# A change to a kernel

A Trainium2 kernel in raw Bass. Each change is traced through the code before it is run; then its result is given, and at the end why.

## The inputs

From the reference program:

~~~python
kernel_name = 'mk_xattn_ffn_d1_seqx_r2_2f3fee'
~~~

The reference program's inputs, by name, type and shape:

~~~text
x: float32 [8, 1024, 512]
ctx_1024: float32 [8, 1024, 512]
L0_xattn_igate_w: float32 [8, 1536]
L0_xattn_igate_b: float32 [8]
L0_xattn_fgate_w: float32 [8, 1536]
L0_xattn_fgate_b: float32 [8]
L0_xattn_norm_w: float32 [512]
L0_ffn_w_gate: float32 [1408, 512]
L0_ffn_w_up: float32 [1408, 512]
L0_ffn_w_down: float32 [512, 1408]
~~~

## The kernel

This version passes the check below. Parts that the changes do not touch are left out, as marked.

~~~python
from contextlib import ExitStack
import numpy as np
import concourse.bass as bass
from concourse import mybir
ALU = mybir.AluOpType
ACT = mybir.ActivationFunctionType
AX = mybir.AxisListType
F32 = mybir.dt.float32
F16 = mybir.dt.float16
BF16 = mybir.dt.bfloat16
I32 = mybir.dt.int32
P = 128
BLOCK = 16
EPS_NORM = 1e-5
EPS_BACKEND = 1e-6
TIE = 1.0 + 2.0 ** -22
# ... lines 17 to 19 left out
XS = 2.0 ** 8
NEGINF = -1.0e30
EXP_LN = "natural_log_exp_and_others"
class Tile:
    def __init__(self, first):
        self.first = first
    slot = property(lambda self: self.first % 8)
    parity = property(lambda self: self.first % 2)
    p = property(lambda self: self.first % 4)
    chunk = property(lambda self: self.first // 4)
    def live(self, total):
        return 0 <= self.first < total
    def at_start(self, n):
        return self.first == n
    def has(self, back):
        return self.first >= back
    def back(self, d):
        return Tile(self.first - d)
    def done(self, back=0, k=1):
        return k * (self.first - back + 1)
    def of(self, k, i):
        return k * self.first + i + 1
    def dma(self, ring, back=0):
        return 16 * ((self.first - back) // ring + 1)
    def pairs(self, back=0):
        return (self.first - back) // 2 + 1
    def quads(self, back=0):
        return (self.first - back) // 4 + 1
    def quads_of(self, k, i, back=0):
        return k * ((self.first - back) // 4) + i + 1
def mlstm_fp4_ffn(nc, x, ctx_in, ig_w, ig_b, fg_w, fg_b, norm_w, w_gate, w_up, w_down, out):
    B, S, E = x.shape
    NH = ig_w.shape[0]
    DH = E // NH
    I = w_gate.shape[0]
    NT = B * S // P
    EC = E // P
    IC = I // P
    HC = NH // 2
    DA = DH + 1
    S2 = P // 2
    GR = 8 * NH
    QR = 4 * NH
    XB, HB = E // BLOCK, I // BLOCK
    PIECES = [(n, min(512, I - n)) for n in range(0, I, 512)]
    NP = len(PIECES)
    assert DH == 64 and E == 512 and B == 8 and I % P == 0 and NP == 3
    max_dram = nc.dram_tensor("max_dram", [NT // 4, GR * S2], F32, kind="Internal").ap()
    xh_dram = nc.dram_tensor("xh_dram", [2, P, E], F32, kind="Internal").ap()
    warp_dram = nc.dram_tensor("warp_dram", [NT // 4, 3 * QR * S2], F32, kind="Internal").ap()
    def tokens(dram, t):
        return dram[2 * t.p:2 * t.p + 2, t.chunk * S2:(t.chunk + 1) * S2, :]
    with ExitStack() as stack:
        def sb(name, shape, dt=F32):
            return stack.enter_context(nc.sbuf_tensor(name, shape, dt))
        def sem(name):
            return stack.enter_context(nc.semaphore(name))
        bank = [stack.enter_context(nc.psum_tensor(f"bank{i}", [P, 512], F32)) for i in range(8)]
# ... lines 78 to 84 stand in the diff
        wgT = [sb(f"wgT{s}", [P, EC, I], F16) for s in "hl"]
        wuT = [sb(f"wuT{s}", [P, EC, I], F16) for s in "hl"]
        wdT = [sb(f"wdT{s}", [P, IC, E], F16) for s in "hl"]
        wfix = sb("wfix", [P, 3])
        xb = sb("xb", [P, E])
# ... lines 90 to 94 left out
        cT = sb("cT", [P, 8, 2, EC, S2])
        gpart = sb("gpart", [P, 2, S2])
        f_abs = sb("f_abs", [GR, S2]); f_exp = sb("f_exp", [GR, S2]); f_log = sb("f_log", [GR, S2]); f_neg = sb("f_neg", [GR, S2])
        ig = sb("ig", [GR, S2])
        F = sb("F", [GR, S2])
        mw = sb("mw", [GR, 2, S2])
        mc = sb("mc", [GR, 2])
        rows = sb("rows", [P, 2, S2])
        cols = sb("cols", [P, 2, 4, QR])
        cn = sb("cn", [P, E])
        mb_D = sb("mb_D", [P, 2, NH, S2])
        mb = mb_D[:, 0]
        D = mb_D[:, 1].rearrange("p (r c) s -> p r c s", r=2)
        wb = sb("wb", [P, 2, HC, S2])
        xw = sb("xw", [P, 2, HC, S2])
        vc = [sb(f"vc{i}", [P, NH, DA]) for i in range(2)]
        vk = sb("vk", [P, NH, DA])
        St = [sb(f"St{i}", [P, 2, HC, DA]) for i in range(4)]
# ... lines 113 to 118 left out
        xn = sb("xn", [P, E]); xz = sb("xz", [P, E], BF16)
        xqs = sb("xqs", [P, 2, E], F16)
        xam = sb("xam", [P, XB]); xs = sb("xs", [P, XB]); xt = sb("xt", [P, XB]); xi = sb("xi", [P, XB])
        xqT = [sb(f"xqT{i}", [P, 2 * EC, P], F16) for i in range(2)]
        stage = sb("stage", [P, EC * I])
        hb = stage[:, 0:I]
# ... lines 125 to 131 left out
        ham = sb("ham", [P, HB])
        hs = sb("hs", [P, HB]); ht = sb("ht", [P, HB]); hinv = sb("hinv", [P, HB]); hs2 = sb("hs2", [P, HB])
        hm = sb("hm", [P, 1]); hpw = sb("hpw", [P, 1]); hr = sb("hr", [P, 1]); osc = sb("osc", [P, 1])
        ob = [sb(f"ob{i}", [P, E]) for i in range(2)]
        GB = 512 // BLOCK
        NG = IC
        WL = (6, 2)
# ... lines 139 to 168 left out
        def blocks(ap):
            return ap.rearrange("p (b k) -> p b k", k=BLOCK)
        def per_block(ap):
            return ap.unsqueeze(2).broadcast_to([ap.shape[0], ap.shape[1], BLOCK])
        def per_head(ap, n):
            return ap.unsqueeze(2).broadcast_to([ap.shape[0], ap.shape[1], n])
        def col(kind, t):
            b = NH * (t.slot % 4)
            return cols[:, t.slot // 4, kind, b:b + NH]
        def pair(t, n):
            b = 2 * ((t.parity * NP + n) % 2)
            return bank[b], bank[b + 1]
        def gates(t):
            bank = R2 if t.first < 8 else DOWN
            return bank[:, 0:P], bank[:, 2 * P:2 * P + S2], bank[0:GR, 2 * P + S2:3 * P]
        RT = R2[:, 3 * P:4 * P]
# ... lines 185 to 190 stand in the diff
            elif t.first < 2:
                bk = bank[3][:, P:P + HC * DA]
            elif t.first < 4:
                bk = R0[:, 0:HC * DA]
            else:
                bk = pair(t.back(2), 1)[0][:, 0:HC * DA]
            return bk.rearrange("p (c d) -> p c d", d=DA)
        S_ = {n: sem("s_" + n) for n in (
            "fill", "const", "g_in", "g_sum", "gT_ps", "gT", "pick", "zero",
            "w_am", "w_wm", "w_row", "w_top", "w_all", "w_pw", "w_ws", "w_wi", "w_xn", "w_zb", "w_z", "w_t", "w_q", "w_qs", "w_tr", "w_hi", "w_lo",
            "x_in", "c_in", "cn_in", "mb_in", "wb_in", "max_out", "warp_out",
            "ln1", "ln1_rs", "ln1_nb", "xh", "x_T", "c_T", "xT", "cT", "cz_in", "xh_out", "xz_in",
            "gate_mm", "gpart", "pick_mm", "gr", "f", "gate", "warp",
            "row34", "mc", "row_T", "cols",
            "D", "mask", "xw", "vc", "vk", "qk", "u_old", "u", "st_mm", "St_old", "St", "sq", "un",
# ... lines 206 to 221 left out
        T = [Tile(n) for n in range(NT)]
# ... lines 223 to 234 left out
        def sp_stored(e, t):
            e.wait_ge(S_["out"], t.done())
            for b in range(2):
                e.dma_start(tokens(out, t)[b], ob[t.parity][HALF[b], :]).then_inc(s_stored[t.parity], 16)
# ... lines 239 to 346 left out
        def sp_g_in(e):
            e.wait_ge(S_["fill"], 5)
            for k, (w, bias) in enumerate(((ig_w, ig_b), (fg_w, fg_b))):
                for par in range(2):
                    at = slice(NH * k + HC * par, NH * k + HC * (par + 1))
# ... lines 352 to 357 left out
        def sp_turn(e, u):
# ... lines 359 to 362 left out
            t5 = Tile(u - 5)
# ... lines 364 to 415 left out
        def pe_gu(e, t, n):
# ... lines 417 to 419 left out
            n0, width = PIECES[n]
# ... lines 421 to 431 left out
            for c in range(EC):
# ... lines 433 to 435 left out
                first, last = c == 0, c == EC - 1
# ... lines 437 to 478 left out
        def pe_gate_mm(e, t):
            if t.slot % 4 == 3:
# ... lines 481 to 490 left out
                for c in range(EC):
                    for part in range(2):
                        for b in range(2):
                            for two in range(2):
                                at = 32 * (2 * b + two)
# ... lines 496 to 608 left out
        def pe_turn(e, u):
            t1 = Tile(u - 1)
            t5 = Tile(u - 5)
# ... lines 612 to 631 left out
            if t5.live(NT):
                pe_qk(e, t5)
# ... lines 634 to 642 left out
            pe_gu(e, T[1], 1); pe_qk(e, T[3]); pe_gu(e, T[1], 2); pe_row_T(e, T[7]); pe_x_T(e, T[8]); pe_c_T(e, T[8]); pe_down(e, T[0], 0); pe_u(e, T[3])
            pe_down(e, T[0], 1); pe_st_mm(e, T[3]); pe_down(e, T[0], 2); pe_qk(e, T[4])
        @block.tensor
        def _(e):
# ... lines 647 to 653 stand in the diff
            bias = col(0, t)
            for par in range(2):
                for c in range(HC):
                    h = par * HC + c
                    i = e.activation(D[:, par, c, :], mb[:, h, :], ACT.Exp, bias=bias[:, h:h + 1], scale=-1.0)
            i.then_inc(S_["D"], 1)
        def act_cols(e, t):
            if t.slot % 4 == 3:
                half = t.slot // 4
                e.wait_ge(S_["row_T"], t.quads())
                if t.has(8):
                    e.wait_ge(S_["vk"], t.done(8))
                    e.wait_ge(S_["nrm"], t.back(8).of(4, 0))
                for k in range(2):
                    e.copy(cols[HALF[k], half, 0:2, :], RT[HALF[0], :].rearrange("s (n k r) -> s k n r", n=2, k=2)[:, k])
                    e.activation(cols[HALF[k], half, 3, :], RT[HALF[1], GR + QR * k:GR + QR * (k + 1)], ACT.Exp)
                for par in range(2):
                    for b in range(2):
                        k = par ^ b
# ... lines 673 to 678 stand in the diff
        def act_sq2(e, t):
            e.wait_ge(S_["nm2"], t.done())
            if t.has(1):
                e.wait_ge(S_["sq2"], t.of(2, -2))
            e.activation(junk2[:, :], x1[t.slot % 4][:, :], ACT.Square, bias=nm2[:, :], accum_out=ss2[:, 0:1]).then_inc(S_["sq2"], 1)
        def act_x1c(e, t):
            if t.at_start(0):
# ... lines 686 to 690 left out
            e.activation(xn[:, :], x1[t.slot % 4][:, :], ACT.Identity, bias=nm2[:, :]).then_inc(S_["x1c"], 1)
        def act_var2(e, t):
            e.wait_ge(S_["sq2"], t.of(2, 0))
            if t.has(1):
                e.wait_ge(S_["sd2"], t.done(1))
            e.activation(ss2[:, 1:2], ss2[:, 0:1], ACT.Copy, bias=EPS_NORM * XS ** -2, scale=XS ** -2 / E).then_inc(S_["sq2"], 1)
        def act_h_hi(e, t, n):
            n0, w = PIECES[n]
# ... lines 699 to 701 left out
            e.copy(hqs[n][:, 0, :], hx[:, n0:n0 + w]).then_inc(s_h_hi[n], 1)
        def act_silu(e, t, n):
            n0, w = PIECES[n]
            if t.at_start(0):
                e.wait_ge(S_["w_pw"], 8)
                e.wait_ge(S_["w_lo"], 2 * NG + (2 * I + n0 + w - 1) // 512 + 1)
# ... lines 708 to 710 left out
            e.activation(sl[:, n0:n0 + w], pair(t, n)[0][:, 0:w], ACT.Silu, scale=wfix[:, 0:1]).then_inc(s_silu[n], 1)
        def act_xz(e, t):
            e.wait_ge(S_["xn"], t.done())
            if t.has(1):
                e.wait_ge(S_["x_q"], t.done(1))
            e.activation(xz[:, :], xn[:, :], ACT.Abs, scale=FP4_ONE).then_inc(S_["xz"], 1)
# ... lines 717 to 722 left out
        def act_cT(e, t):
# ... lines 724 to 726 left out
            e.copy(cT[:, t.slot, :, :, :].rearrange("p b c s -> p c b s"), R1[:, :].rearrange("p (c b s) -> p c b s", c=EC, b=2)).then_inc(S_["cT"], 1)
        def act_x_hi(e, t):
# ... lines 729 to 734 left out
            e.copy(xqs[:, 0, :], xn[:, :]).then_inc(S_["x_hi"], 1)
        def act_gpart(e, t):
            if t.slot % 4 == 3:
# ... lines 738 to 742 left out
                e.wait_ge(S_["gate_mm"], t.quads())
                if t.has(4):
                    e.wait_ge(S_["pick_mm"], t.quads(4))
                e.activation(gpart[:, :, :].rearrange("p t s -> p (t s)"), gates(t)[0], ACT.Identity, bias=gbias[:, :]).then_inc(S_["gpart"], 1)
        def act_ln1_sum(e, t):
            if t.has(4):
                e.wait_ge(S_["x_in"], 64 + 32 * (t.first - 3))
            else:
                e.wait_ge(s_x1_in[t.first] if t.first < 2 else S_["x_in"], 32 if t.first < 2 else 64)
# ... lines 752 to 806 left out
        def act_hz(e, t, n):
# ... lines 808 to 810 left out
            n0, w = PIECES[n]
# ... lines 812 to 834 left out
        def act_sq(e, t):
# ... lines 836 to 841 left out
            e.activation(sq[:, :, :], uc[:, :, 0:DH], ACT.Square, scale=DH ** -0.5).then_inc(S_["sq"], 1)
# ... lines 843 to 845 left out
        def act_w_z(e, m, b):
# ... lines 847 to 852 left out
            if not in_psum(n):
                e.activation(wz[n % 4], group(m, b), ACT.Abs, scale=FP4_ONE).then_inc(S_["w_z"], 1)
                return
            e.activation(wz[n % 4], group(m, b), ACT.Abs, scale=FP4_ONE).then_inc(S_["w_zb"], 1)
# ... lines 857 to 867 left out
        def act_turn(e, u):
# ... lines 869 to 872 left out
            t5 = Tile(u - 5)
# ... lines 874 to 901 left out
            if tn.live(NT):
                act_ln1_sum(e, tn)
            if t9.live(NT):
                act_hz(e, t9, 2)
# ... lines 906 to 911 stand in the diff
                act_xz(e, t7)
            if t1.live(NT):
                act_f_abs(e, t1)
                act_f_neg(e, t1)
# ... lines 916 to 920 left out
            if t1.live(NT):
                act_ig(e, t1)
            if t8.live(NT):
                act_silu(e, t8, 1)
# ... lines 925 to 930 stand in the diff
                act_sq(e, t6)
            if t7.live(NT):
                act_x_hi(e, t7)
            if t8.live(NT):
# ... lines 935 to 938 left out
            if t5.live(NT):
                act_D(e, t5)
# ... lines 941 to 977 left out
            turns(e, act_turn, END)
            act_end(e)
        def pool_sch(e, t):
            e.wait_ge(S_["ve"], t.done())
# ... lines 982 to 994 stand in the diff
            last = wb[:, :, :, S2 - 1].unsqueeze(3).broadcast_to([P, 2, HC, DA])
            e.tensor_tensor(St[t.p][:, :, :, :], St[t.p][:, :, :, :], last, ALU.mult).then_inc(S_["St_old"], 1)
        def pool_h_qs(e, t, n):
            n0, w = PIECES[n]
            e.wait_ge(s_h_q[n], t.done())
            e.wait_ge(S_["hs2"], t.done())
            e.tensor_tensor(blocks(hx[:, n0:n0 + w]), blocks(hx[:, n0:n0 + w]),
                            per_block(hs2[:, n0 // BLOCK:(n0 + w) // BLOCK]), ALU.mult).then_inc(s_h_qs[n], 1)
        def pool_rs2(e, t):
            e.wait_ge(S_["sq2"], t.of(2, 1))
            if t.has(1):
                e.wait_ge(S_["xs"], t.done(1))
                e.wait_ge(S_["sd2"], t.done(1))
            e.tensor_tensor(rs2[:, :], ss2[:, 1:2], mhalf[:, 0:1], ALU.pow).then_inc(S_["rs2"], 1)
        def pool_vc(e, t):
            if t.at_start(0):
                e.wait_ge(S_["zero"], 1)
            e.wait_ge(S_["cn_in"], t.of(64, 63))
            e.wait_ge(S_["cols"], t.quads())
            if t.has(2):
                e.wait_ge(S_["u"], t.done(2))
            e.tensor_tensor(vc[t.parity][:, :, 0:DH].rearrange("p (c r) d -> p r c d", r=2),
                            cn[:, :].rearrange("p (c r d) -> p r c d", r=2, d=DH),
                            per_head(col(1, t), DH).rearrange("p (r c) d -> p r c d", r=2), ALU.subtract).then_inc(S_["vc"], 1)
        def pool_vk(e, t):
            e.wait_ge(S_["vc"], t.done())
            if t.has(1):
                e.wait_ge(S_["st_mm"], t.done(1))
            e.tensor_tensor(vk[:, :, :].rearrange("p (c r) d -> p r c d", r=2), vc[t.parity][:, :, :].rearrange("p (c r) d -> p r c d", r=2),
                            per_head(col(3, t), DA).rearrange("p (r c) d -> p r c d", r=2), ALU.mult).then_inc(S_["vk"], 1)
        def pool_xw(e, t):
            e.wait_ge(S_["wb_in"], t.of(32, 31))
            e.wait_ge(S_["xT"], t.done())
            if t.has(1):
                e.wait_ge(S_["u"], t.done(1))
            e.tensor_tensor(xw[:, :, :, :], xT[:, t.slot, :, :].rearrange("p c (b s) -> p b c s", b=2), wb[:, :, :, :], ALU.mult).then_inc(S_["xw"], 1)
        def pool_x_qs(e, t):
            e.wait_ge(S_["x_q"], t.done())
            e.wait_ge(S_["xs"], t.done())
            e.tensor_tensor(blocks(xn[:, :]), blocks(xn[:, :]), per_block(xs[:, :]), ALU.mult).then_inc(S_["x_qs"], 1)
        def pool_ln1_rs(e, t):
            e.wait_ge(S_["ln1"], t.of(4, 3))
            if t.has(1):
                e.wait_ge(S_["xh"], t.done(1))
            e.tensor_tensor(rs1[:, :], ss1[:, 2:3], mhalf[:, 0:1], ALU.pow).then_inc(S_["ln1_rs"], 1)
        def pool_ln1_nb(e, t):
            e.wait_ge(S_["ln1_rs"], t.done())
            e.tensor_tensor(nb1[:, :], nm1[:, :], rs1[:, :], ALU.mult).then_inc(S_["ln1_nb"], 1)
        def pool_hx(e, t, n):
            n0, w = PIECES[n]
            e.wait_ge(S_["hinv"], t.of(1, n) if final(t) else t.done())
            if t.has(1):
                e.wait_ge(s_h_lo[n], t.done(1))
            e.tensor_tensor(blocks(hx[:, n0:n0 + w]), blocks(hb[:, n0:n0 + w]),
                            per_block(hinv[:, n0 // BLOCK:(n0 + w) // BLOCK]), ALU.mult).then_inc(s_hx[n], 1)
        def pool_un(e, t):
            if t.at_start(0):
                e.wait_ge(S_["g_in"], 16 * 13)
                e.wait_ge(S_["xh"], T[3].done())
            e.wait_ge(s_uc[0], t.done())
            e.wait_ge(s_uc[1], t.done())
            if t.has(1):
                e.wait_ge(S_["x1"], t.done(1))
            e.tensor_tensor(un[:, :, :], uc[:, :, 0:DH], nw[:, :, :], ALU.mult).then_inc(S_["un"], 1)
        def pool_fill(e):
            e.memset(g_xc, 0.0).then_inc(S_["fill"], 1)
            e.memset(g_v, 0.0).then_inc(S_["fill"], 1)
            e.memset(gbias[:, :], 0.0).then_inc(S_["fill"], 1)
            e.wait_ge(S_["fill"], 1)
            for par in range(2):
                means = g_xc[:, E:2 * E].rearrange("m (c r d) -> m r c d", r=2, d=DH)[:, par]
                e.affine_select(out=means, in_=means, compare_op=ALU.not_equal, fill=1.0 / DH, base=-2 * NH - HC * par,
                                pattern=[[-1, HC], [0, DH]], channel_multiplier=1).then_inc(S_["fill"], 1)
            e.memset(mhalf[:, :], -0.5).then_inc(S_["const"], 1)
            e.memset(ident[:, :], 0.0)
            e.memset(ones[:, :], 1.0).then_inc(S_["fill"], 1)
# ... lines 1071 to 1076 stand in the diff
            for c in range(4):
                e.wait_ge(S_["pick"], 2 + c)
                e.affine_select(out=spot[c // 2][c % 2], in_=spot[c // 2][c % 2], compare_op=ALU.not_equal, fill=1.0, base=-32 * c,
                                pattern=[[-1, 3 * NH]], channel_multiplier=1).then_inc(S_["pick"], 1)
            e.wait_ge(S_["pick"], 6)
            for k in range(2):
                for b in range(2):
                    for two in range(2):
                        for par in range(2):
                            to = pick[:, k, :].rearrange("p (q k n r c) -> p q k n r c", q=3, k=2, n=4, r=2)
                            e.tensor_scalar(to[:, :, par ^ b, 2 * two + k, par, :],
                                            spot[b][two].rearrange("p (q r c) -> p q r c", q=3, r=2)[:, :, par, :], 1.0, None, ALU.mult).then_inc(S_["pick"], 1)
        def pool_zero(e):
            for i in range(4):
                e.memset(St[i][:, :, :, :], 0.0)
            for i in range(2):
                e.memset(vc[i][:, :, DH:DA], 1.0)
            e.memset(mc[:, :], NEGINF).then_inc(S_["zero"], 1)
        def pool_w_xn(e, m, b):
            e.wait_ge(S_["w_wi"], 2 * len(PARTS) * m + 2 * (1 if b < PARTS[0][1] else 2))
            e.tensor_tensor(blocks(group(m, b)), blocks(group(m, b)), per_block(wi[:, b * GB:(b + 1) * GB]), ALU.mult).then_inc(S_["w_xn"], 1)
        def pool_w_qs(e, m, b):
            e.wait_ge(S_["w_q"], m * NG + b + 1)
            e.wait_ge(S_["w_ws"], m + 1)
# ... lines 1101 to 1118 stand in the diff
            if t6.live(NT):
                pool_vc(e, t6)
            if t9.live(NT):
                pool_h_qs(e, t9, 1)
            if t6.live(NT):
# ... lines 1124 to 1134 stand in the diff
            if tn.live(NT):
                pool_ln1_rs(e, tn)
                pool_ln1_nb(e, tn)
            if t8.live(NT):
                pool_hx(e, t8, 1)
        def pool_start(e):
            pool_pick(e); pool_fill(e); pool_zero(e); pool_w_xn(e, 0, 0); pool_w_xn(e, 0, 1); pool_ln1_rs(e, T[0]); pool_ln1_nb(e, T[0]); pool_w_xn(e, 0, 2)
            pool_w_xn(e, 0, 3); pool_ln1_rs(e, T[1]); pool_ln1_nb(e, T[1]); pool_w_xn(e, 0, 4); pool_w_xn(e, 0, 5); pool_ln1_rs(e, T[2]); pool_w_qs(e, 0, 0)
            pool_w_xn(e, 0, 6); pool_w_qs(e, 0, 1); pool_w_xn(e, 0, 7); pool_ln1_nb(e, T[2]); pool_w_qs(e, 0, 2); pool_w_qs(e, 0, 3); pool_w_xn(e, 0, 8)
# ... lines 1144 to 1162 stand in the diff
            pool_hx(e, z, 1); pool_h_qs(e, z, 0); pool_h_qs(e, z, 1); pool_hx(e, z, 2); pool_h_qs(e, z, 2)
        @block.gpsimd
        def _(e):
            pool_start(e)
            turns(e, pool_turn, END)
            pool_end(e)
        def dve_out(e, t):
            e.wait_ge(s_down[2], t.done())
            e.wait_ge(S_["osc"], t.done())
            if t.has(2):
                e.wait_ge(s_stored[t.parity], 2 * t.dma(2, 2))
            e.scalar_tensor_tensor(ob[t.parity][:, :], down_bank(t)[:, :], osc[:, :], x1[t.slot % 4][:, :], ALU.mult, ALU.add).then_inc(S_["out"], 1)
        def dve_hn(e, t):
            e.wait_ge(S_["sch"], t.done())
            e.wait_ge(S_["un"], t.done())
            e.tensor_tensor(un[:, :, :], un[:, :, :], per_head(sch[:, :], DH), ALU.mult).then_inc(S_["hn"], 1)
        def dve_x1(e, t):
# ... lines 1180 to 1183 left out
            e.scalar_tensor_tensor(x1[t.slot % 4][:, :], un[:, :, :].rearrange("p h d -> p (h d)"), 1.0, x1[t.slot % 4][:, :],
                                   ALU.mult, ALU.add, accum_out=sum2[:, :]).then_inc(S_["x1"], 1)
        def dve_h_t(e, t, n):
            n0, w = PIECES[n]
            e.wait_ge(s_hz[n], t.done())
            e.scalar_tensor_tensor(hx[:, n0:n0 + w], hz[:, n0:n0 + w], MAGIC, hx[:, n0:n0 + w], ALU.max, ALU.add).then_inc(s_h_t[n], 1)
        def dve_h_q(e, t, n):
            n0, w = PIECES[n]
            e.wait_ge(s_h_t[n], t.done())
            e.scalar_tensor_tensor(hx[:, n0:n0 + w], hz[:, n0:n0 + w], MAGIC, hx[:, n0:n0 + w], ALU.max, ALU.subtract).then_inc(s_h_q[n], 1)
        def dve_osc(e, t):
            e.wait_ge(S_["hp"], t.of(4, 2))
            if t.has(1):
                e.wait_ge(S_["out"], t.done(1))
# ... lines 1198 to 1204 stand in the diff
            n0, w = PIECES[n]
            e.wait_ge(s_silu[n], t.done())
            if t.has(1):
                e.wait_ge(s_hx[n], t.done(1))
            e.scalar_tensor_tensor(hb[:, n0:n0 + w], pair(t, n)[1][:, 0:w], wfix[:, 1:2], sl[:, n0:n0 + w], ALU.mult, ALU.mult).then_inc(s_h[n], 1)
# ... lines 1210 to 1220 stand in the diff
        def dve_xs(e, t):
            e.wait_ge(S_["xam"], t.done())
# ... lines 1223 to 1243 stand in the diff
        def dve_x_q(e, t):
            e.wait_ge(S_["x_t"], t.done())
            e.scalar_tensor_tensor(xn[:, :], xz[:, :], MAGIC, xn[:, :], ALU.max, ALU.subtract).then_inc(S_["x_q"], 1)
        def dve_x_lo(e, t):
            e.wait_ge(S_["x_hi"], t.done())
# ... lines 1249 to 1260 stand in the diff
            e.wait_ge(S_["ht"], t.of(1, n))
            for k in range(NP):
                e.wait_ge(s_hx[k], t.done(1))
# ... lines 1264 to 1270 stand in the diff
                for n in range(NP):
                    e.wait_ge(s_hx[n], t.done(1))
# ... lines 1273 to 1279 stand in the diff
                e.wait_ge(S_["osc"], t.done(1))
            e.tensor_scalar(hpw[:, :].bitcast(I32), hm[:, :].bitcast(I32), EXPONENT, None, ALU.bitwise_and).then_inc(S_["hp"], 1)
        def dve_hr(e, t):
            e.wait_ge(S_["hp"], t.of(4, 2))
            e.reciprocal(hr[:, :], hpw[:, :]).then_inc(S_["hp"], 1)
        def dve_hs2(e, t):
            e.wait_ge(S_["hp"], t.of(4, 3))
# ... lines 1287 to 1293 stand in the diff
                e.wait_ge(S_["f"], t.quads_of(2, 1))
                if t.has(4):
                    e.wait_ge(S_["mc"], t.quads(4))
                e.tensor_tensor_scan(F[:, :], f_neg[:, :], f_log[:, :], 0.0, ALU.add, ALU.add).then_inc(S_["gate"], 1)
        def dve_a(e, t):
            if t.slot % 4 == 3:
                e.wait_ge(S_["gate"], t.quads_of(3, 0))
                e.wait_ge(S_["gr"], t.quads_of(4, 3))
                if t.has(4):
                    e.wait_ge(S_["row_T"], t.quads(4))
                e.tensor_tensor(rows[0:GR, 0, :], ig[:, :], F[:, :], ALU.add).then_inc(S_["gate"], 1)
        def dve_M(e, t):
            if t.at_start(3):
                e.wait_ge(S_["zero"], 1)
            if t.slot % 4 == 3:
                half = t.slot // 4
                e.wait_ge(S_["gate"], t.quads_of(3, 1))
                if t.has(4):
                    e.wait_ge(S_["max_out"], t.dma(4, 4))
                    e.wait_ge(S_["warp"], t.quads(4))
                    e.wait_ge(S_["mc"], t.quads(4))
                e.tensor_tensor_scan(mw[:, 0, :], rows[0:GR, 0, :], rows[0:GR, 0, :], mc[:, half:half + 1], ALU.max, ALU.max).then_inc(S_["gate"], 1)
        def dve_row3(e, t):
            if t.slot % 4 == 3:
                e.wait_ge(S_["gate"], t.quads_of(3, 2))
                if t.has(4):
                    e.wait_ge(S_["row_T"], t.quads(4))
                e.tensor_tensor(rows[0:GR, 1, :], F[:, :], mw[:, 0, :], ALU.subtract).then_inc(S_["row34"], 1)
        def dve_row4(e, t):
            if t.slot % 4 == 3:
                e.wait_ge(S_["gate"], t.quads_of(3, 2))
                if t.has(4):
                    e.wait_ge(S_["row_T"], t.quads(4))
                e.tensor_scalar(rows[GR:2 * GR, 1, :], rows[0:GR, 0, :], mw[:, 0, S2 - 1:S2], None, ALU.subtract).then_inc(S_["row34"], 1)
        def dve_mc(e, t):
            if t.slot % 4 == 3:
                half = 1 - t.slot // 4
                e.wait_ge(S_["warp"], t.quads())
                e.tensor_tensor(mc[:, half:half + 1], mw[:, 0, S2 - 1:S2], F[:, S2 - 1:S2], ALU.subtract).then_inc(S_["mc"], 1)
        def dve_St(e, t):
            if t.at_start(0):
                e.wait_ge(S_["zero"], 1)
            e.wait_ge(S_["St_old"], t.done())
            e.wait_ge(S_["st_mm"], t.done())
            for b in range(2):
                i = e.tensor_tensor(St[t.p][:, b, :, :], state_sum(t, b), St[t.p][:, b, :, :], ALU.add)
            i.then_inc(S_["St"], 1)
        def dve_nr_neg(e, t):
            e.wait_ge(s_uc[0], t.done())
            e.wait_ge(s_uc[1], t.done())
            e.wait_ge(S_["cols"], t.quads())
            if t.has(1):
                e.wait_ge(S_["nrm"], t.of(4, -2))
            w3 = col(2, t).rearrange("p (r c) -> p c r", r=2)
            e.scalar_tensor_tensor(nr[:, :].rearrange("p (c r) -> p c r", r=2), uc[:, :, DH].rearrange("p (c r) -> p c r", r=2),
                                   -1.0, w3, ALU.mult, ALU.max).then_inc(S_["nrm"], 1)
        def dve_nr(e, t):
            e.wait_ge(S_["nrm"], t.of(4, 0))
            e.tensor_tensor(nr[:, :], uc[:, :, DH], nr[:, :], ALU.max).then_inc(S_["nrm"], 1)
        def dve_nq(e, t):
            e.wait_ge(S_["nrm"], t.of(4, 1))
            if t.has(1):
                e.wait_ge(S_["nrm"], t.of(4, -1))
            e.tensor_scalar(nq[:, :], nr[:, :], EPS_BACKEND, EPS_NORM ** 0.5, ALU.add, ALU.mult).then_inc(S_["nrm"], 1)
        def dve_n2(e, t):
            e.wait_ge(S_["nrm"], t.of(4, 2))
            if t.has(1):
                e.wait_ge(S_["ve"], t.done(1))
            e.tensor_tensor(n2[:, :], nq[:, :], nq[:, :], ALU.mult).then_inc(S_["nrm"], 1)
# ... lines 1363 to 1377 left out
        def dve_w_am(e, m, b):
            at = b * WL[m % 2] // NG
            e.wait_ge(s_wl[m % 2][at], 16 * (m // 2 + 1) * len([i for i in range(NG) if i * WL[m % 2] // NG == at]))
            e.tensor_reduce(wam[m][:, b * GB:(b + 1) * GB], blocks(group(m, b)), AX.X, ALU.max, apply_absolute_value=True).then_inc(S_["w_am"], 1)
        def dve_w_wi(e, m, k):
            b0, b1 = PARTS[k]
            at = slice(b0 * GB, b1 * GB)
# ... lines 1385 to 1445 left out
        def dve_turn(e, u):
            t1 = Tile(u - 1)
            t5 = Tile(u - 5)
# ... lines 1449 to 1607 left out
~~~

## The check

Each version is built for the chip and then run in the instruction-level simulator with its race detector on. The run must end, and the outputs must be finite and agree with the reference within bounds. A version can fail by a data race, a semaphore race, a deadlock, NaN or inf, wrong values, a read of memory that it has not written, or a refusal by the build. The simulator fills memory that was never written with NaN and refuses most reads of bytes that still belong to an earlier tile.

## Change 1, to the kernel above

~~~diff
--- before.py
+++ after.py
@@ -78,7 +78,7 @@
         DOWN, R0, R1, R2 = bank[4], bank[5], bank[6], bank[7]
         ident = sb("ident", [P, P])
         pick = sb("pick", [P, 2, 3 * GR])
-        mhalf = sb("mhalf", [P, NH])
+        mhalf = sb("mhalf", [P, NH]); hidden = sb("hidden", [P, S2])
         nw = sb("nw", [P, NH, DH])
         gbias = sb("gbias", [P, 1])
         gT = sb("gT", [P, 2 * EC, 32])
@@ -185,6 +185,16 @@
         WROW = bank[3][:, 0:P]
         U = [b[:, 0:HC * DA].rearrange("p (c d) -> p c d", d=DA) for b in (R2, R0)]
         HALF = [slice(0, P // 2), slice(P // 2, P)]
+        def small(t, sbuf, at, n):
+            return R1[:, at:at + n] if t.first >= 9 else sbuf[:, :]
+        def ham_of(t):
+            return small(t, ham, 260, HB)
+        def hs_of(t):
+            return small(t, hs, 260 + HB, HB)
+        def xam_of(t):
+            return small(t, xam, 260 + 2 * HB, XB)
+        def xi_of(t):
+            return small(t, xi, 260 + 2 * HB + XB, XB)
         def state_sum(t, b):
             if b == 0:
                 bk = R1[:, 0:HC * DA]
@@ -647,7 +657,7 @@
             pe_start(e)
             turns(e, pe_turn)
         def act_D(e, t):
-            e.wait_ge(S_["mb_in"], t.of(32, 31))
+            e.wait_ge(S_["mask"], t.done())
             e.wait_ge(S_["cols"], t.quads())
             if t.has(1):
                 e.wait_ge(S_["u"], t.done(1))
@@ -673,6 +683,21 @@
                         i = e.activation(cols[HALF[b], half, 2, :].rearrange("s (n r c) -> s r n c", n=4, r=2)[:, par],
                                          RT[HALF[1], QR * k:QR * (k + 1)].rearrange("s (n r c) -> s r n c", n=4, r=2)[:, par], ACT.Exp)
                 i.then_inc(S_["cols"], 1)
+        def act_St_old(e, t):
+            e.wait_ge(S_["wb_in"], t.of(32, 31))
+            e.wait_ge(S_["u"], t.done())
+            for b in range(2):
+                for c in range(HC):
+                    i = e.activation(St[t.p][:, b, c, :], St[t.p][:, b, c, :], ACT.Identity, scale=wb[:, b, c, S2 - 1:S2])
+            i.then_inc(S_["St_old"], 1)
+        def act_vk(e, t):
+            e.wait_ge(S_["vc"], t.done())
+            e.wait_ge(S_["cols"], t.quads())
+            if t.has(1):
+                e.wait_ge(S_["st_mm"], t.done(1))
+            for h in range(NH):
+                i = e.activation(vk[:, 2 * (h % HC) + h // HC, :], vc[t.parity][:, 2 * (h % HC) + h // HC, :], ACT.Identity, scale=col(3, t)[:, h:h + 1])
+            i.then_inc(S_["vk"], 1)
         def act_nm2(e, t):
             e.wait_ge(S_["x1"], t.done())
             e.activation(nm2[:, :], sum2[:, :], ACT.Copy, scale=-1.0 / E).then_inc(S_["nm2"], 1)
@@ -906,6 +931,8 @@
                 act_h_hi(e, t9, 1)
             if t6.live(NT):
                 x1_load(e, t6)
+            if t6.live(NT):
+                act_vk(e, t6)
             if t1.live(NT):
                 act_gpart(e, t1)
             if t7.live(NT):
@@ -925,6 +952,7 @@
             if t6.live(NT):
                 act_uc(e, t6, 1)
                 act_uc(e, t6, 0)
+                act_St_old(e, t6)
             if tn.live(NT):
                 act_ln1_mean(e, tn)
             if t6.live(NT):
@@ -982,13 +1010,11 @@
             if t.has(1):
                 e.wait_ge(S_["hn"], t.done(1))
             e.tensor_tensor(sch[:, :], ve[:, :], mhalf[:, :], ALU.pow).then_inc(S_["sch"], 1)
-        def pool_mask(e, t, k):
-            e.wait_ge(S_["D"], t.done())
-            if k == 0:
-                e.wait_ge(S_["mask"], t.of(2, 0))
-            part = mb_D[0:S2 * (k + 1), 1, :, :]
-            e.affine_select(out=part, in_=part, compare_op=ALU.is_ge, fill=0.0, base=S2 * k,
-                            pattern=[[0, NH], [1, S2]], channel_multiplier=-1).then_inc(S_["mask"], 1)
+        def pool_mask(e, t):
+            if t.at_start(0):
+                e.wait_ge(S_["fill"], 9)
+            e.wait_ge(S_["mb_in"], t.of(32, 31))
+            e.tensor_tensor(mb, mb, hidden[:, :].unsqueeze(1).broadcast_to([P, NH, S2]), ALU.add).then_inc(S_["mask"], 1)
         def pool_St_old(e, t):
             e.wait_ge(S_["wb_in"], t.of(32, 31))
             e.wait_ge(S_["u"], t.done())
@@ -1071,6 +1097,12 @@
             e.wait_ge(S_["fill"], 6)
             e.affine_select(out=ident[:, :], in_=ident[:, :], compare_op=ALU.not_equal, fill=1.0, base=0,
                             pattern=[[-1, P]], channel_multiplier=1).then_inc(S_["const"], 1)
+            e.memset(hidden[:, :], 0.0).then_inc(S_["fill"], 1)
+            for k in (1, 0):
+                e.wait_ge(S_["fill"], 8 - k)
+                part = hidden[0:S2 * (k + 1), :]
+                e.affine_select(out=part, in_=part, compare_op=ALU.is_ge, fill=3.0e38, base=S2 * k,
+                                pattern=[[1, S2]], channel_multiplier=-1).then_inc(S_["fill"], 1)
         def pool_pick(e):
             e.memset(uc[:, 0:4, 0:24], 0.0).then_inc(S_["pick"], 1)
             e.memset(pick[:, :, :], 0.0).then_inc(S_["pick"], 1)
@@ -1101,18 +1133,15 @@
             e.tensor_tensor(blocks(group(m, b)), blocks(group(m, b)), per_block(ws[:, b * GB:(b + 1) * GB]), ALU.mult).then_inc(S_["w_qs"], 1)
         def pool_turn(e, u):
             tn = Tile(u + 1)
+            t5 = Tile(u - 5)
             t6 = Tile(u - 6)
             t7 = Tile(u - 7)
             t8 = Tile(u - 8)
             t9 = Tile(u - 9)
             if t9.live(NT):
                 pool_hx(e, t9, 0)
-            if t6.live(NT):
-                pool_mask(e, t6, 1)
             if t7.live(NT):
                 pool_rs2(e, t7)
-            if t6.live(NT):
-                pool_mask(e, t6, 0)
             if t9.live(NT):
                 pool_h_qs(e, t9, 0)
                 pool_hx(e, t9, 2)
@@ -1124,11 +1153,10 @@
                 pool_xw(e, t6)
             if t9.live(NT):
                 pool_h_qs(e, t9, 2)
-            if t6.live(NT):
-                pool_vk(e, t6)
-                pool_St_old(e, t6)
             if t7.live(NT):
                 pool_x_qs(e, t7)
+            if t5.live(NT):
+                pool_mask(e, t5)
             if t6.live(NT):
                 pool_sch(e, t6)
                 pool_un(e, t6)
@@ -1144,19 +1172,19 @@
             pool_w_qs(e, 0, 4); pool_ln1_rs(e, T[3]); pool_w_xn(e, 0, 9); pool_ln1_nb(e, T[3]); pool_w_xn(e, 0, 10); pool_w_qs(e, 0, 5); pool_w_xn(e, 1, 0)
             pool_w_qs(e, 0, 6); pool_w_qs(e, 0, 7); pool_w_qs(e, 0, 8); pool_w_xn(e, 1, 1); pool_w_xn(e, 1, 2); pool_w_qs(e, 0, 9); pool_w_xn(e, 1, 3)
             pool_w_qs(e, 0, 10); pool_ln1_rs(e, T[4]); pool_ln1_nb(e, T[4]); pool_w_xn(e, 1, 4); pool_w_xn(e, 1, 5); pool_w_qs(e, 1, 0); pool_w_xn(e, 1, 6)
-            pool_w_xn(e, 1, 7); pool_ln1_rs(e, T[5]); pool_w_qs(e, 1, 1); pool_w_xn(e, 1, 8); pool_w_qs(e, 1, 2); pool_xw(e, T[0]); pool_mask(e, T[0], 1)
-            pool_mask(e, T[0], 0); pool_ln1_nb(e, T[5]); pool_vc(e, T[0]); pool_w_xn(e, 1, 9); pool_w_xn(e, 1, 10); pool_w_qs(e, 1, 3); pool_w_qs(e, 1, 4)
+            pool_w_xn(e, 1, 7); pool_ln1_rs(e, T[5]); pool_w_qs(e, 1, 1); pool_w_xn(e, 1, 8); pool_w_qs(e, 1, 2); pool_xw(e, T[0]);
+            pool_mask(e, T[0]); pool_ln1_nb(e, T[5]); pool_vc(e, T[0]); pool_w_xn(e, 1, 9); pool_w_xn(e, 1, 10); pool_w_qs(e, 1, 3); pool_w_qs(e, 1, 4)
             pool_w_qs(e, 1, 5); pool_w_xn(e, 2, 0); pool_vk(e, T[0]); pool_w_xn(e, 2, 1); pool_w_qs(e, 1, 6); pool_w_qs(e, 1, 7); pool_w_xn(e, 2, 2)
             pool_w_xn(e, 2, 3); pool_St_old(e, T[0]); pool_un(e, T[0]); pool_vc(e, T[1]); pool_w_qs(e, 1, 8); pool_w_qs(e, 1, 9); pool_ln1_rs(e, T[6]); pool_vk(e, T[1])
-            pool_ln1_nb(e, T[6]); pool_mask(e, T[1], 1); pool_xw(e, T[1]); pool_w_xn(e, 2, 4); pool_w_qs(e, 1, 10); pool_mask(e, T[1], 0); pool_sch(e, T[0])
-            pool_w_xn(e, 2, 5); pool_w_xn(e, 2, 6); pool_w_xn(e, 2, 7); pool_St_old(e, T[1]); pool_rs2(e, T[0]); pool_w_qs(e, 2, 0); pool_w_qs(e, 2, 1); pool_un(e, T[1])
-            pool_mask(e, T[2], 1); pool_x_qs(e, T[0]); pool_mask(e, T[2], 0); pool_w_qs(e, 2, 2); pool_w_xn(e, 2, 8); pool_sch(e, T[1]); pool_ln1_rs(e, T[7]); pool_w_qs(e, 2, 3)
+            pool_ln1_nb(e, T[6]); pool_xw(e, T[1]); pool_w_xn(e, 2, 4); pool_w_qs(e, 1, 10); pool_mask(e, T[1]); pool_sch(e, T[0])
+            pool_w_xn(e, 2, 5); pool_w_xn(e, 2, 6); pool_w_xn(e, 2, 7); pool_St_old(e, T[1]); pool_mask(e, T[2]); pool_rs2(e, T[0]); pool_w_qs(e, 2, 0); pool_w_qs(e, 2, 1); pool_un(e, T[1])
+            pool_x_qs(e, T[0]); pool_w_qs(e, 2, 2); pool_w_xn(e, 2, 8); pool_sch(e, T[1]); pool_ln1_rs(e, T[7]); pool_w_qs(e, 2, 3)
             pool_vc(e, T[2]); pool_ln1_nb(e, T[7]); pool_w_qs(e, 2, 4); pool_w_qs(e, 2, 5); pool_w_xn(e, 2, 9); pool_rs2(e, T[1])
             pool_w_qs(e, 2, 6); pool_w_qs(e, 2, 7); pool_vk(e, T[2]); pool_w_xn(e, 2, 10); pool_w_qs(e, 2, 8); pool_x_qs(e, T[1]); pool_xw(e, T[2])
-            pool_w_qs(e, 2, 9); pool_w_qs(e, 2, 10); pool_St_old(e, T[2]); pool_un(e, T[2]); pool_mask(e, T[3], 1); pool_ln1_rs(e, T[8]); pool_ln1_nb(e, T[8]); pool_hx(e, T[0], 2)
-            pool_hx(e, T[0], 0); pool_mask(e, T[3], 0); pool_hx(e, T[0], 1); pool_sch(e, T[2]); pool_h_qs(e, T[0], 0); pool_rs2(e, T[2]); pool_h_qs(e, T[0], 1)
+            pool_w_qs(e, 2, 9); pool_w_qs(e, 2, 10); pool_St_old(e, T[2]); pool_mask(e, T[3]); pool_un(e, T[2]); pool_ln1_rs(e, T[8]); pool_ln1_nb(e, T[8]); pool_hx(e, T[0], 2)
+            pool_hx(e, T[0], 0); pool_hx(e, T[0], 1); pool_sch(e, T[2]); pool_h_qs(e, T[0], 0); pool_rs2(e, T[2]); pool_h_qs(e, T[0], 1)
             pool_ln1_rs(e, T[9]); pool_ln1_nb(e, T[9]); pool_h_qs(e, T[0], 2); pool_vc(e, T[3]); pool_xw(e, T[3]); pool_vk(e, T[3]); pool_x_qs(e, T[2])
-            pool_St_old(e, T[3]); pool_un(e, T[3]); pool_sch(e, T[3]); pool_hx(e, T[1], 1); pool_ln1_rs(e, T[10]); pool_ln1_nb(e, T[10])
+            pool_St_old(e, T[3]); pool_un(e, T[3]); pool_sch(e, T[3]); pool_hx(e, T[1], 1); pool_mask(e, T[4]); pool_ln1_rs(e, T[10]); pool_ln1_nb(e, T[10])
         def pool_end(e):
             a, z = T[NT - 2], T[NT - 1]
             pool_hx(e, a, 0); pool_h_qs(e, a, 0); pool_hx(e, a, 2); pool_h_qs(e, a, 1); pool_h_qs(e, a, 2); pool_hx(e, z, 0)
@@ -1198,7 +1226,7 @@
             e.tensor_scalar(osc[:, :], hpw[:, :], 2.0 ** -11, wfix[:, 2:3], ALU.mult, ALU.mult).then_inc(S_["osc"], 1)
         def dve_C(e, t, par):
             e.wait_ge(S_["qk"], t.done())
-            e.wait_ge(S_["mask"], t.of(2, 1))
+            e.wait_ge(S_["D"], t.done())
             e.tensor_tensor(D[:, par, :, :].rearrange("p c s -> p (c s)"), (R0, R1)[par][:, 0:HC * S2],
                             D[:, par, :, :].rearrange("p c s -> p (c s)"), ALU.mult).then_inc(s_C[par], 1)
         def dve_h(e, t, n):
@@ -1210,11 +1238,11 @@
         def dve_ham(e, t, n):
             n0, w = PIECES[n]
             e.wait_ge(s_h[n], t.done())
-            e.tensor_reduce(ham[:, n0 // BLOCK:(n0 + w) // BLOCK], blocks(hb[:, n0:n0 + w]), AX.X, ALU.max,
+            e.tensor_reduce(ham_of(t)[:, n0 // BLOCK:(n0 + w) // BLOCK], blocks(hb[:, n0:n0 + w]), AX.X, ALU.max,
                             apply_absolute_value=True).then_inc(S_["ham"], 1)
         def dve_xam(e, t):
             e.wait_ge(S_["x1c"], t.done())
-            e.tensor_reduce(xam[:, :], blocks(xn[:, :]), AX.X, ALU.max, apply_absolute_value=True).then_inc(S_["xam"], 1)
+            e.tensor_reduce(xam_of(t), blocks(xn[:, :]), AX.X, ALU.max, apply_absolute_value=True).then_inc(S_["xam"], 1)
         def dve_sd2(e, t):
             e.wait_ge(S_["rs2"], t.done())
             e.tensor_scalar(sd2[:, :], ss2[:, 1:2], rs2[:, :], TIE * 1e-12 * XS, ALU.mult, ALU.mult).then_inc(S_["sd2"], 1)
@@ -1223,21 +1251,21 @@
             e.wait_ge(S_["rs2"], t.done())
             if t.has(1):
                 e.wait_ge(S_["x_qs"], t.done(1))
-            e.tensor_scalar(xs[:, :], xam[:, :], rs2[:, :], 6.0 * XS * 1e-12, ALU.mult, ALU.max).then_inc(S_["xs"], 1)
+            e.tensor_scalar(xs[:, :], xam_of(t), rs2[:, :], 6.0 * XS * 1e-12, ALU.mult, ALU.max).then_inc(S_["xs"], 1)
         def dve_xt(e, t):
             e.wait_ge(S_["sd2"], t.done())
             e.wait_ge(S_["xam"], t.done())
-            e.tensor_scalar(xt[:, :], xam[:, :], TIE / 6, sd2[:, :], ALU.mult, ALU.max).then_inc(S_["xi"], 1)
+            e.tensor_scalar(xt[:, :], xam_of(t), TIE / 6, sd2[:, :], ALU.mult, ALU.max).then_inc(S_["xi"], 1)
         def dve_xi(e, t):
             e.wait_ge(S_["xi"], t.of(2, 0))
-            e.reciprocal(xi[:, :], xt[:, :]).then_inc(S_["xi"], 1)
+            e.reciprocal(xi_of(t), xt[:, :]).then_inc(S_["xi"], 1)
         def dve_h_lo(e, t, n):
             n0, w = PIECES[n]
             e.wait_ge(s_h_hi[n], t.done())
             e.tensor_tensor(hqs[n][:, 1, :], hx[:, n0:n0 + w], hqs[n][:, 0, :], ALU.subtract).then_inc(s_h_lo[n], 1)
         def dve_xn(e, t):
             e.wait_ge(S_["xi"], t.of(2, 1))
-            e.tensor_tensor(blocks(xn[:, :]), blocks(xn[:, :]), per_block(xi[:, :]), ALU.mult).then_inc(S_["xn"], 1)
+            e.tensor_tensor(blocks(xn[:, :]), blocks(xn[:, :]), per_block(xi_of(t)), ALU.mult).then_inc(S_["xn"], 1)
         def dve_x_t(e, t):
             e.wait_ge(S_["xz"], t.done())
             e.scalar_tensor_tensor(xn[:, :], xz[:, :], MAGIC, xn[:, :], ALU.max, ALU.add).then_inc(S_["x_t"], 1)
@@ -1249,12 +1277,12 @@
             e.tensor_tensor(xqs[:, 1, :], xn[:, :], xqs[:, 0, :], ALU.subtract).then_inc(S_["x_lo"], 1)
         def dve_ht(e, t):
             e.wait_ge(S_["ham"], t.of(3, 2))
-            e.tensor_scalar(ht[:, :], ham[:, :], TIE / 6, TIE * 1e-12, ALU.mult, ALU.max).then_inc(S_["ht"], 1)
+            e.tensor_scalar(ht[:, :], ham_of(t), TIE / 6, TIE * 1e-12, ALU.mult, ALU.max).then_inc(S_["ht"], 1)
         def dve_ht_piece(e, t, n):
             n0, w = PIECES[n]
             at = slice(n0 // BLOCK, (n0 + w) // BLOCK)
             e.wait_ge(S_["ham"], t.of(3, n))
-            e.tensor_scalar(ht[:, at], ham[:, at], TIE / 6, TIE * 1e-12, ALU.mult, ALU.max).then_inc(S_["ht"], 1)
+            e.tensor_scalar(ht[:, at], ham_of(t)[:, at], TIE / 6, TIE * 1e-12, ALU.mult, ALU.max).then_inc(S_["ht"], 1)
         def dve_hinv_piece(e, t, n):
             n0, w = PIECES[n]
             at = slice(n0 // BLOCK, (n0 + w) // BLOCK)
@@ -1264,7 +1292,7 @@
             e.reciprocal(hinv[:, at], ht[:, at]).then_inc(S_["hinv"], 1)
         def dve_hs(e, t):
             e.wait_ge(S_["ham"], t.of(3, 2))
-            e.tensor_scalar(hs[:, :], ham[:, :], 1.0 / 6, 1e-12, ALU.mult, ALU.max).then_inc(S_["hp"], 1)
+            e.tensor_scalar(hs_of(t), ham_of(t), 1.0 / 6, 1e-12, ALU.mult, ALU.max).then_inc(S_["hp"], 1)
         def dve_hinv(e, t):
             e.wait_ge(S_["ht"], t.done())
             if t.has(1):
@@ -1273,7 +1301,7 @@
             e.reciprocal(hinv[:, :], ht[:, :]).then_inc(S_["hinv"], 1)
         def dve_hm(e, t):
             e.wait_ge(S_["hp"], t.of(4, 0))
-            e.tensor_reduce(hm[:, :], hs[:, :], AX.X, ALU.max).then_inc(S_["hp"], 1)
+            e.tensor_reduce(hm[:, :], hs_of(t), AX.X, ALU.max).then_inc(S_["hp"], 1)
         def dve_hpw(e, t):
             e.wait_ge(S_["hp"], t.of(4, 1))
             if t.has(1):
@@ -1287,7 +1315,7 @@
             if t.has(1):
                 for n in range(NP):
                     e.wait_ge(s_h_qs[n], t.done(1))
-            e.tensor_scalar(hs2[:, :], hs[:, :], hr[:, :], 2.0 ** 11, ALU.mult, ALU.mult).then_inc(S_["hs2"], 1)
+            e.tensor_scalar(hs2[:, :], hs_of(t), hr[:, :], 2.0 ** 11, ALU.mult, ALU.mult).then_inc(S_["hs2"], 1)
         def dve_F(e, t):
             if t.slot % 4 == 3:
                 e.wait_ge(S_["gr"], t.quads_of(4, 1))
~~~

### Trace

**Step 1. The hunks, in order.**
- a. New SBUF tensor `hidden` [128, 64] fp32.
- b. `small`, `ham_of`, `hs_of`, `xam_of`, `xi_of`: for `t.first >= 9` these four statistics live in PSUM `R1` (bank 6) from column 260.
- c. `act_D` waits on `mask` at `t.done()` in place of `mb_in`.
- d. New ScalarE `act_St_old` (scales `St`, increments `St_old`) and `act_vk` (writes `vk`, increments `vk`).
- e. `act_turn` calls both for `t6`.
- f. `pool_mask` becomes one in-place add of `hidden` to `mb`, one `mask` increment per tile.
- g. `pool_fill` builds `hidden`, three more `fill` increments.
- h. `pool_turn` drops the old masks, `pool_vk` and `pool_St_old`, and calls `pool_mask(e, t5)`.
- i. `pool_start` re-places `pool_mask` for T[0] to T[4].
- j. `dve_C` waits on `D` in place of `mask`.
- k. The VectorE functions on `ham`, `hs`, `xam`, `xi` use the new accessors.

**Step 2. Columns in `R1`.** `NG = IC`, and `pool_start` runs groups 0 to 10, so IC = 11, I = 1408, HB = 88, XB = 32. `ham` takes columns 260 to 347, `hs` 348 to 435, `xam` 436 to 467 and `xi` 468 to 499. All end below 512. The columns are fp32, so the writes have a 4-byte dtype.

**Step 3. Are the PSUM operands legal?** Every printed user is a `dve_` function. `pool_h_qs` reads `hs2`, `pool_hx` reads `hinv`, `pool_x_qs` reads `xs`, and all three stay in SBUF, so GpSimd never touches PSUM. Each changed instruction has one PSUM tensor input: `dve_hs` reads `ham_of(t)` only, and `dve_xn` reads `xn` from SBUF and `xi_of(t)` from PSUM. The Trainium skill, page "PSUM — Partial Sum Buffer", allows VectorE one such input. Writer and readers of a statistic use the same `t`, so they switch memory together at tile 9.

**Step 4. Who else uses `R1`?**
- `dve_C` reads `R1[:, 0:HC * S2]`, columns 0 to 255, which hold the `qk` result.
- `state_sum(t, 0)` is `R1[:, 0:HC * DA]`, columns 0 to 259.
- `act_cT` runs `e.copy(cT[:, t.slot, ...], R1[:, :].rearrange("p (c b s) -> p c b s", c=EC, b=2))`, which is 4 × 2 × 64 = 512 columns, the whole bank.

Column 260 clears the first two users and not the third. `act_cT` has no condition on the tile in its printed copy line, and `cT` is a ring of 8 slots indexed by `t.slot`. The body of `pe_c_T`, the waits of `act_cT` and the part of the turns that would call them after T[8] are left out.

**Step 5. Are the new accesses ordered against the other engines on bank 6?** The Trainium skill, page "PSUM — Partial Sum Buffer", states that two engines on one bank and quadrant collide even at different addresses. All the new accesses span 128 partitions, hence all four quadrants.
- Tile 9, `dve_xam`: waits on `x1c` at 10 only, then writes columns 436 to 467.
- `dve_xi` waits on `xi` at `t.of(2, 0)` = 19 and writes 468 to 499; `dve_xn` waits for 20 and reads them.
- `dve_ham` waits on `s_h[n]` only; `dve_hs`, `dve_hm` and `dve_hs2` wait on `ham`, `hp` and `s_h_qs`.

None of these waits names `qk`, `st_mm`, `c_T` or `cT`. The diff has no hunk inside any TensorE function or inside `act_cT`, so nothing there gains a wait on `xam`, `xi`, `ham` or `hp`. `pe_turn` calls `pe_qk(e, t5)` in every turn. In a middle turn u, TensorE fills `R1` for tile u−5 while VectorE handles tiles u−7 to u−9 in the same bank. `ham` lives from the three `dve_ham` pieces to `dve_hs`, and `hs` lives to `dve_hs2`, so these accesses are spread over much of the turn. The existing handoff was laid out for the old readers `dve_C`, `dve_St` and `act_cT`. The printed lines leave new VectorE accesses unordered against TensorE writes of bank 6. Where `act_cT` runs during these turns, the overlap is also byte for byte in columns 260 to 499. The first such access is `dve_xam` for tile 9.

**Step 6. The `fill` count.** Printed increments before the change: three memsets, two selects and `ones`, which is 6, matching `wait_ge(S_["fill"], 6)`. The `hidden` memset makes 7. For k = 1 the wait is 8 − 1 = 7, and the select makes 8. For k = 0 the wait is 8, and the select makes 9. `pool_mask` for T[0] waits for 9. All increments come from one queue, and earlier thresholds 1, 5 and 6 are unaffected. `hidden` is fully written before its first read.

**Step 7. Mask values.** For k = 1 the select over 128 partitions keeps 0 where 64 + s − p ≥ 0. For partitions 0 to 63 that always holds, and for 64 to 127 it means s ≥ p − 64. For k = 0 partitions 0 to 63 keep 0 where s ≥ p. Elsewhere the value is 3.0e38. `act_D` computes exp(−mb + bias), and −3.0e38 plus a moderate bias is finite in fp32 and gives 0. That equals the old `fill=0.0`.

**Step 8. The `mask` and `D` chain.** `mb_in` at 32(t+1) → `pool_mask` → `mask` at t+1 → `act_D` → `D` at t+1 → `dve_C`. Counts agree: T[0] to T[4] are in `pool_start`. The last start calls are `pool_ln1_rs` for T[10] and `pool_vc` for T[3], so the turns begin at u = 10, where t5 is tile 5. The GpSimd write of `mb` precedes `act_D` by semaphore, so anything that waits for `D` also follows it. The wait of the `mb` load is left out.

**Step 9. A cycle from the new positions?** `pool_mask(T[1])` follows `pool_xw(T[1])`, which needs `u` of tile 0 only. `pool_mask(T[2])` follows `pool_St_old(T[1])`, which needs `u` of tile 1, and that depends on `mask` of tile 1, already issued. T[3] and T[4] repeat this. In the turn, `pool_mask(t5)` follows `pool_x_qs(t7)` and `act_D(t5)` comes late in `act_turn`. The printed order shows no cycle; the ScalarE start sequence is left out.

**Step 10. `act_vk` and `act_St_old`.** GpSimd covers tiles 0 to 3 and ScalarE covers t6 from tile 4. `act_vk` for tile 4 waits on `st_mm` at 4, which follows `vk` of tile 3, so the increments stay ordered. `act_St_old` for tile 4 waits on `u` at 5, and `pool_St_old(T[3])` precedes `pool_vc` of tile 4 in issue order. The index `2 * (h % HC) + h // HC` gives h = 5 → 3, which is c = 1, r = 1 in `"p (c r) d"`, as in `pool_vk`.

**Step 11. Weighing.** No illegal operand and no space problem appears, so the build should accept the kernel. Tiles 0 to 8 keep their statistics in SBUF, and steps 6 to 10 give no certain earlier fault. From tile 9 on, VectorE writes and reads bank 6, and the wait of `dve_xam` does not tie it to TensorE's latest writes there. Overwritten statistics would spoil values later, but the unordered access comes first. The forecast is a data race on `R1`.

Verdict before the run: it fails with a data race (chance of passing: 14 in 100).

### Result

The version failed with a data race.

~~~text
PsumBankConflict: PSUM bank conflict (core 0): DVE WRITE(bank6) and the earlier PE WRITE(bank6) both use PSUM bank 6, partitions 0-31, and nothing orders them: the earlier instruction is PE instruction #1748 and engine DVE is only synchronized with PE instructions through #1699.
Prior Instruction I-5110 :  PE Matmult out=[dt.float32@bank6_set+192:[[512, 64], [1, 64]]] in=[dt.float32@xT_set+263616:[[4096, 64], [1, 64]], dt.float32@cT_set+263616:[[4096, 64], [1, 64]]] start_tensor_calc=True stop_tensor_calc=True tile_size=(64, 64) tile_position=(64, 0)  update:S[s_qk]++1
Current Instruction I-29003 : DVE TensorReduce wait:S[s_x1c]>=10 out=[dt.float32@bank6_set+436:[[512, 128], [1, 32]]] in=[dt.float32@xn_set:[[512, 128], [16, 32], [1, 16]]] op=AluOpType.max axis=AxisListType.X apply_absolute_value=True  update:S[s_xam]++1
~~~

## Trying a fix

Step 5 found this fault. The current `DVE TensorReduce` is `dve_xam` for tile 9 (`s_x1c` >= 10, column 436); the earlier `PE Matmult` (#1748, `s_qk`) likely belongs to `qk` of tile 10. VectorE knows TensorE only through #1699. A repair must keep later tiles' R1 writes away.

~~~diff
--- before.py
+++ after.py
@@ -187,5 +187,5 @@
         HALF = [slice(0, P // 2), slice(P // 2, P)]
         def small(t, sbuf, at, n):
-            return R1[:, at:at + n] if t.first >= 9 else sbuf[:, :]
+            return R1[:, at:at + n] if t.first >= NT - 1 else sbuf[:, :]
         def ham_of(t):
             return small(t, ham, 260, HB)
~~~

Only the last tile now keeps `ham`, `hs`, `xam` and `xi` in `R1`, so no later tile's `qk`, `st_mm` or `c_T` follows them. `dve_C` and likely `dve_St` of that tile come earlier in the VectorE order and carry the waits on TensorE. Semaphore counts and space stay as they were. The left-out `down_bank` or tail may still use `R1`, and the moved ScalarE work was never checked to the end. Chance of passing: 62 in 100.

The patched version passed the check.

The run confirms that the last tile's statistics can stay in `R1` without a conflict in the simulator; the patched version was not run on a chip. The patch cures the fault but gives up PSUM placement from tile 9 to `NT - 2`. "A repair must keep later tiles' R1 writes away" is too strong: semaphore waits could also order them. The tail's use of `R1` and the places of `dve_C` and `dve_St` in the VectorE order rested on left-out lines.

## Why change 1 failed

The rule is from the Trainium skill, page "PSUM — Partial Sum Buffer": two engines on one bank and 32-partition quadrant collide at any address, so disjoint columns protect nothing. Before the change these statistics stayed in SBUF, and `dve_C`, the printed VectorE reader of the `qk` result, waits on `qk`.

On a chip (not run), an overlap in time would raise `PSUM_COLLISION`, status 1004, and that page says a colliding VectorE write is mostly dropped.

The trace in hindsight. Step 5 decided it, and step 2's column arithmetic holds.

Step 9 says `pool_xw(T[1])` "needs `u` of tile 0 only"; it also waits on `wb_in` at 64 and `xT` at 2. Step 3 says each changed instruction has one PSUM tensor input; `dve_ham`, `dve_xam` and `dve_xi` have none, as they read SBUF and only write PSUM. Step 5 says `pe_turn` calls `pe_qk(e, t5)` in every turn; the call stands under `if t5.live(NT)`, so it stops after the last tile.

Step 5's "existing handoff" and the `act_cT` overlap of steps 4 and 5 rested on left-out lines, and the message does not show that overlap. Steps 8 and 9 also leaned on omitted lines.

The patched version keeps the new mask chain and `act_St_old`. The simulator reports no deadlock or race there, which settles nothing about the chip.

To carry over. When a change moves data into a PSUM bank that another engine also reads or writes, check that semaphores, directly or through a chain, order each new access against that engine's accesses to the same bank and quadrant. Disjoint columns in the same bank and quadrant give no protection.
